# A change to a kernel

A Trainium2 kernel in raw Bass. Each change is traced through the code before it is run; then its result is given, and at the end why.

## The inputs

From the reference program:

~~~python
kernel_name = 'mk_seq_preln_d2_jaxref_r8_cf7c97'
~~~

The reference program's inputs, by name, type and shape:

~~~text
L0_attn_hidden_states: float32 [1, 1024, 512]
L0_attn_in_proj_w: float32 [10304, 512]
L0_attn_conv_weight: float32 [6144, 4]
L0_attn_conv_bias: float32 [6144]
L0_attn_dt_bias: float32 [64]
L0_attn_A_log: float32 [64]
L0_attn_D: float32 [64]
L0_attn_norm_weight: float32 [4096]
L0_attn_out_proj_w: float32 [512, 4096]
L0_ffn_gate_qweight: int32 [64, 1376]
L0_ffn_gate_scales: float32 [4, 1376]
L0_ffn_gate_qzeros: int32 [4, 172]
L0_ffn_gate_g_idx: int32 [512]
L0_ffn_up_qweight: int32 [64, 1376]
L0_ffn_up_scales: float32 [4, 1376]
L0_ffn_up_qzeros: int32 [4, 172]
L0_ffn_up_g_idx: int32 [512]
L0_ffn_down_qweight: int32 [172, 512]
L0_ffn_down_scales: float32 [10, 512]
L0_ffn_down_qzeros: int32 [10, 64]
L0_ffn_down_g_idx: int32 [1376]
L1_attn_Wq: float32 [512, 16, 32]
L1_attn_bq: float32 [16, 32]
L1_attn_Wk: float32 [512, 16, 8]
L1_attn_bk: float32 [16, 8]
L1_attn_Wv: float32 [512, 16, 8]
L1_attn_bv: float32 [16, 8]
L1_ffn_W_base: float32 [512, 512]
L1_ffn_b_base: float32 [512]
L1_ffn_W_router: float32 [8, 512]
L1_ffn_A: float32 [8, 16, 512]
L1_ffn_B: float32 [8, 512, 16]
~~~

## The kernel

This version passes the check below. Parts that the changes do not touch are left out, as marked.

~~~python
from contextlib import ExitStack
import numpy as np
import concourse.bass as bass
from concourse import mybir
F32 = mybir.dt.float32
F32R = mybir.dt.float32r
BF16 = mybir.dt.bfloat16
I32 = mybir.dt.int32
U32 = mybir.dt.uint32
ALU = mybir.AluOpType
ACT = mybir.ActivationFunctionType
AX = mybir.AxisListType
P = 128
L = 1024
D = 512
KT = D // P
HALF = L // 2
NC = L // P
CH = NC // 2
H = 64
HD = 64
G = 8
HG = H // G
GW = HG * HD
NS = 128
TAPS = 4
TILES = GW // P + 2
TB, TC = TILES - 2, TILES - 1
WT = TILES + KT + GW // P
RAW = 4
EPS = 1e-5
LOG_FLOOR = -87.0
PART = 3
# ... lines 34 to 36 left out
INTER = 1376
GRP = 128
NT = -(-INTER // P)
GU = D // GRP
GD = INTER // GRP
NI = NT * P
# ... lines 43 to 46 left out
def wait(eng, sem, count):
    if isinstance(count, int) and count <= 0:
        return
    eng.wait_ge(sem, count)
def at(eng, value):
    return value if isinstance(value, int) else eng.snap(value)
def three_pass(pe, out, lhs, rhs, k_tiles, lo_ready=None):
    for k in range(k_tiles):
        for n in range(2):
            pe.matmul(out, lhs(k)[0], rhs(k)[n], start=(k == 0 and n == 0), stop=False)
    if lo_ready:
        lo_ready()
    for k in range(k_tiles):
        last = pe.matmul(out, lhs(k)[1], rhs(k)[0], start=False, stop=(k == k_tiles - 1))
    return last
def mixer(nc, io, ctx, x_res, ident, mean_var2, rstd2, q_prep):
    def sb(name, shape, dt=F32):
        return ctx.enter_context(nc.sbuf_tensor(name, shape, dt))
    def pb(name):
        return ctx.enter_context(nc.psum_tensor(name, [P, 512], F32))
    def sem(name):
        return ctx.enter_context(nc.semaphore(name))
# ... lines 69 to 72 left out
    w_lo = sb("w_lo", [P, WT, 512], F32R)
# ... lines 74 to 90 left out
    gate = sb("gate", [P, GW])
# ... lines 92 to 107 left out
    mean_var = sb("mean_var", [P, NC, 2])
    rstd = sb("rstd", [P, NC])
# ... lines 110 to 187 left out
    def _(sp):
# ... lines 189 to 202 left out
        def load_w(g, w):
            row = at(sp, (g * WT + w) * P)
# ... lines 205 to 262 left out
    def _(pool):
# ... lines 264 to 302 left out
        def w_rest(g, w):
            n = g * WT + w
            pool.wait_ge(s_whi, n + 1)
            pool.tensor_tensor(w_lo[:, w, :], w_raw[:, w % RAW, :], w_hi[:, w, :].bitcast(F32), ALU.subtract)\
                .then_inc(s_wlo, 1)
# ... lines 308 to 323 left out
    def _(act):
# ... lines 325 to 333 left out
        def tile_in(T, g, j, bank=None):
# ... lines 335 to 337 left out
            act.activation(conv[:, j % 2, :], p[:], ACT.Identity, bias=conv_w[:, bass.ds(g, 1), j, TAPS],
                           scale=conv_w[:, bass.ds(g, 1), j, TAPS - 1]).then_inc(s_cin, 1)
# ... lines 340 to 400 left out
        act.activation(t_e, t_e, ACT.Exp, scale=-1.0).then_inc(dt_ac, 1)
# ... lines 402 to 405 left out
        act.activation(t_rem, t_r, ACT.Exp, scale=-1.0).then_inc(dt_ac, 1)
# ... lines 407 to 427 left out
    def _(ve):
        def tile_taps(T, g, j, hf, steps, bank=None):
# ... lines 430 to 459 left out
        def residual(m, c):
# ... lines 461 to 463 left out
            ve.scalar_tensor_tensor(out=x_res[:, c, :], in0=p_y[:], scalar=g_rstd[:, c % 2:c % 2 + 1],
                                    in1=x_res[:, c, :], op0=ALU.mult, op1=ALU.add).then_inc(s_res, 1)
        def w_rest(g, w):
            ve.wait_ge(s_whi, g * WT + w + 1)
            raw, hi, lo = w_raw[:, w % RAW, :], w_hi[:, w, :].bitcast(F32), w_lo[:, w, :]
            if w < TILES + KT:
                ve.tensor_tensor(lo, raw, hi, ALU.subtract).then_inc(s_wloo, 1)
            else:
                ve.scalar_tensor_tensor(out=lo, in0=raw, scalar=norm_w[:, bass.ds(g, 1), w - TILES - KT],
                                        in1=hi, op0=ALU.mult, op1=ALU.subtract).then_inc(s_wloo, 1)
        def row_stats(g, k):
            ve.wait_ge(s_res, g * NC + k + 1)
            ve.bn_stats(stats[:, k, :], x_res[:, k, :]).then_inc(l2_st, 1)
            ve.wait_ge(l2_st, k + 1)
            ve.bn_aggr(mean_var2[:, k, :], stats[:, k, :]).then_inc(l2_var, 1)
        def variance_of(chunks):
            ve.wait_ge(l2_var, NC - 1 if chunks.stop < NC else NC + 1)
            ve.tensor_scalar(rstd2[:, chunks], mean_var2[:, chunks, 1], EPS, None, ALU.add).then_inc(l2_var, 1)
        def small_operands():
# ... lines 483 to 491 left out
            ve.tensor_tensor(q_rest, q_raw, q_parts[0], ALU.subtract).then_inc(s_q_ve, 1)
            ve.tensor_scalar(q_zero1, q_zero4, 1.0, None, ALU.add).then_inc(s_q_ve, 1)
            ve.tensor_tensor(q_index_f[:], q_index_f[:], q_index, ALU.add).then_inc(s_q_ve, 1)
# ... lines 495 to 500 left out
            ve.tensor_tensor(q_rest, q_rest, q_parts[1], ALU.subtract).then_inc(s_q_ve, 1)
            ve.wait_ge(s_q_ve, 11)
            ve.tensor_copy(q_parts[2], q_rest).then_inc(s_q_ve, 1)
        def group(g, last):
# ... lines 505 to 509 left out
            ve.tensor_scalar(d_g[:], d_b[:, bass.ds(g * HG, HG)], 1.0, None, ALU.mult).then_inc(s_head, 1)
            for c in range(NC):
# ... lines 512 to 519 left out
                ve.tensor_tensor(gm, p_gb[:, 0:P], tri[:], ALU.mult).then_inc(s_gm, 1)
# ... lines 521 to 553 left out
                if c > 0:
                    ve.wait_ge(s_std, st)
                    ve.tensor_tensor(state[:], p_x[:], state_dec[:], ALU.add).then_inc(s_stu, 1)
# ... lines 557 to 564 left out
                if c > 0:
                    ve.wait_ge(s_txd, st)
                    ve.tensor_tensor(y[:, c % 2, :], y[:, c % 2, :], p_y[:], ALU.add).then_inc(s_y, 1)
                else:
# ... lines 569 to 571 left out
                    ve.tensor_tensor(y[:, c % 2, :], x_d[:], p_y[:], ALU.add).then_inc(s_y, 1)
# ... lines 573 to 575 left out
                ve.tensor_tensor(z[:], y[:, c % 2, :], gate[:], ALU.mult).then_inc(s_z, 1)
# ... lines 577 to 581 left out
        def ln_rest(c):
            ve.wait_ge(ln_hi, c + 1)
            ve.tensor_tensor(xn_lo[:, :, c * P:(c + 1) * P], (p_x, p_in)[c % 2][:].rearrange("p (k t) -> p k t", k=KT),
                             xn_hi[:, :, c * P:(c + 1) * P].bitcast(F32), ALU.subtract).then_inc(ln_lo, 1)
        for c in range(NC + 3):
            if c < NC:
                ve.wait_ge(s_x[c], 16)
                ve.bn_stats(stats[:, c, :], x_res[:, c, :]).then_inc(ln_st, 1)
            if 2 <= c < NC + 2:
                ve.wait_ge(ln_rs, c)
                wait(ve, ln_tr, c - 3)
                ve.tensor_scalar(xnt[:, c % 2, :], x_res[:, c - 2, :], mean_var[:, c - 2, 0:1],
                                 rstd[:, c - 2:c - 1], ALU.subtract, ALU.mult).then_inc(ln_xn, 1)
            if c < NC:
                ve.wait_ge(ln_st, c + 1)
                ve.bn_aggr(mean_var[:, c, :], stats[:, c, :]).then_inc(ln_var, 1)
            if 3 <= c:
                ln_rest(c - 3)
            if c < NC:
                ve.wait_ge(ln_var, 2 * c + 1)
                ve.tensor_scalar(rstd[:, c:c + 1], mean_var[:, c, 1:2], EPS, None, ALU.add).then_inc(ln_var, 1)
            if c == CH:
                ve.wait_ge(s_const, 16 * 6)
            if c == CH + 1:
# ... lines 606 to 610 left out
                ve.memset(t_mask[:, 0:HALF:P], 0.0).then_inc(s_split_dt, 1)
        for a in range(2):
            rows = slice(a * H, (a + 1) * H)
# ... lines 614 to 617 left out
        ve.tensor_scalar(t_w, t_e, 1.0, None, ALU.add).then_inc(dt_ve, 1)
        ve.wait_ge(dt_ve, 5)
        ve.tensor_scalar(t_dt, t_w, -1.0, None, ALU.add).then_inc(dt_ve, 1)
        ve.tensor_scalar(t_v, t_v, 0.0, None, ALU.max).then_inc(dt_ve, 1)
        ve.wait_ge(dt_ve, 7)
        ve.tensor_tensor(t_dt, t_e, t_dt, ALU.subtract).then_inc(dt_ve, 1)
        ve.wait_ge(dt_ve, 8)
        ve.wait_ge(dt_ac, 5)
        ve.tensor_tensor(t_dt, t_dt, t_rem, ALU.mult).then_inc(s_split_dt, 1)
        ve.wait_ge(s_split_dt, 3)
        ve.tensor_tensor(t_dt, t_dt, t_r, ALU.add).then_inc(dt_ve, 1)
        ve.tensor_scalar(head_c[:, 2:3], head_c[:, 3:4], -1.0, None, ALU.mult).then_inc(dt_ve, 1)
        ve.wait_ge(dt_ve, 10)
        ve.tensor_tensor(t_dt, t_dt, t_v, ALU.add).then_inc(ln_st, 1)
        ve.wait_ge(ln_st, NC + 1)
        ve.tensor_scalar(t_a, t_dt, head_c[:, 2:3], LOG_FLOOR, ALU.mult, ALU.max).then_inc(ln_st, 1)
        ve.wait_ge(ln_st, NC + 2)
        ve.wait_ge(s_split_dt, 2)
        ve.tensor_tensor_scan(t_cum, t_mask, t_a, 0.0, ALU.mult, ALU.add).then_inc(ln_st, 1)
        ve.wait_ge(ln_st, NC + 3)
        cum_c = t_cum.rearrange("p (c t) -> p c t", t=P)
        ve.tensor_tensor(t_rem.rearrange("p (c t) -> p c t", t=P), cum_c[:, :, P - 1:P].broadcast_to([P, CH, P]),
                         cum_c, ALU.subtract).then_inc(dt_ve, 1)
        ve.tensor_copy(t_parts[0], t_cum).then_inc(dt_ve, 1)
        ve.wait_ge(dt_ve, 12)
        ve.tensor_tensor(t_r, t_cum, t_parts[0], ALU.subtract).then_inc(ln_st, 1)
# ... lines 644 to 646 left out
        ve.tensor_tensor(t_parts[2], t_r, t_parts[1], ALU.subtract).then_inc(dt_ve, 1)
# ... lines 648 to 656 left out
        ve.tensor_tensor(dtw_t[:], dtw_t[:], dt_t[:], ALU.mult).then_inc(dt_ve, 1)
# ... lines 658 to 670 left out
    def _(pe):
        def conv_tile(T, g, j, hf, bank=None):
            if bank is None:
                if bank_of(j) is p_tile:
                    wait(pe, s_tap, tapped(g, hf, {2: 1, 4: 3}.get(j, j)))
# ... lines 676 to 680 left out
            three_pass(pe, (bank_of(j) if bank is None else bank)[:],
                       lambda k: (w_hi[:, j, k * P:(k + 1) * P], w_lo[:, j, k * P:(k + 1) * P]),
                       lambda k: (xn_hi[:, k, half_cols(hf)], xn_lo[:, k, half_cols(hf)]), KT).then_inc(s_prj, 1)
# ... lines 684 to 688 left out
        def gate_product(m, c):
            wait(pe, s_sg, m)
            cs = slice(c * P, (c + 1) * P)
            three_pass(pe, p_gate[:], lambda k: (xn_hi[:, k, cs], xn_lo[:, k, cs]),
                       lambda k: (w_hi[:, TILES + k, :], w_lo[:, TILES + k, :]), KT).then_inc(s_gate, 1)
# ... lines 694 to 706 left out
        def group(g, last):
            for c in range(NC):
# ... lines 709 to 729 left out
                for _, tg, j, hf in left:
                    pe.wait_ge(s_tap, tapped(tg, hf, j) + TAPPED[hf])
# ... lines 732 to 782 left out
        for src, dst in ((t_dt, p_gate), (t_cum, p_y), (t_rem, p_gb), (None, p_d0)):
            for b in range(CH):
                rows_c = src[:, b * P:(b + 1) * P] if src is not None \
                    else t_cum[:, (b + 1) * P - 1:(b + 1) * P].broadcast_to([P, P])
                mm = pe.transpose(dst[:, b * P:(b + 1) * P], rows_c, ident[:])
# ... lines 788 to 795 left out
        group(0, False)
        with pe.Fori(1, G - 1) as g:
            group(g, False)
# ... lines 799 to 805 stand in the diff
        return ctx.enter_context(nc.psum_tensor(name, [P, 512], F32))
    def sem(name):
        return ctx.enter_context(nc.semaphore(name))
# ... lines 809 to 822 stand in the diff
    zp_gu = sb("zp_gu", [GU, 8, 2 * NI // 8], BF16)
    zp_d = sb("zp_d", [P, 8, D // 8], BF16)
# ... lines 825 to 833 stand in the diff
    f_gu, f_d, f_shift, f_scales, f_scales_d, f_hot = (
        sem(f"f_{k}") for k in ("gu", "d", "shift", "scales", "scales_d", "hot"))
# ... lines 836 to 843 stand in the diff
    def is_last(t):
        return isinstance(t, int) and t == LAST_T
    def dest(wd, w, t, m):
        return wd[:, bass.ds(t, 1), :].rearrange("p a n -> p (a n)") if m == 2 else w[:, m, :]
    def both_tiles(eng, tile):
        tile(0, 0)
        tile(1, 1)
        with eng.Fori(1, NT // 2) as i:
# ... lines 852 to 854 left out
    def half_of(hf):
        return slice(hf * HALF, (hf + 1) * HALF)
    @block.sync
# ... lines 858 to 865 stand in the diff
        sp.dma_start(sc_gu[:], q_prep["sc_gu"].rearrange("k p n -> (k p n)").rearrange("(r n) -> r n", n=2 * NI))\
            .then_inc(f_scales, 16)
        sp.dma_start(zp_gu[:], q_prep["zp_gu"].rearrange("p n -> (p n)").rearrange("(i g n) -> g i n", i=8, g=GU))\
            .then_inc(f_scales, 16)
        sp.dma_start(shift[:], io["shift"]).then_inc(f_shift, 16)
        for m in range(2):
            load_q(0, m)
        sp.dma_start(gi_d0, index["gi_d"][:, 0:L].broadcast_to([PART * GD, L])).then_inc(f_d, 16)
        sp.dma_start(gi_d1, index["gi_d"][:, L:NI].broadcast_to([PART * GD, NI - L])).then_inc(f_d, 16)
        sp.wait_ge(f_zero, 3)
        sp.dma_start(sc_d[0:PART * GD, :], q_prep["sc_d"].rearrange("k p n -> (k p n)")
                     .rearrange("(r n) -> r n", n=D)).then_inc(f_scales_d, 16)
        sp.dma_start(zp_d[0:GD, :, :], q_prep["zp_d"].rearrange("p n -> (p n)").rearrange("(i g n) -> g i n", i=8, g=GD))\
            .then_inc(f_scales_d, 16)
# ... lines 880 to 888 stand in the diff
            pool.wait_ge(s_hi, 3 * t + m + 1)
            pool.tensor_tensor(w_lo[:, m, :], wf[:, slot, :], w_hi[:, m, :].bitcast(F32), ALU.subtract)\
                .then_inc(s_lo, 1)
        for a in (sc_d, zp_d, hot_d):
# ... lines 893 to 902 stand in the diff
        def round_w(t, m, slot):
            u = 3 * t + m
            act.wait_ge(s_wf, u + 1)
# ... lines 906 to 915 stand in the diff
                           ACT.Copy).then_inc(ln_hi, 1)
            if c == CH:
# ... lines 918 to 948 stand in the diff
                             ALU.subtract, ALU.mult).then_inc(ln_xn, 1)
        def norm_rest(c):
            ve.wait_ge(ln_hi, c + 1)
            ve.tensor_tensor(xn_lo[:, :, c * P:(c + 1) * P], p_n[c][:].rearrange("p (k t) -> p k t", k=KT),
                             xn_hi[:, :, c * P:(c + 1) * P].bitcast(F32), ALU.subtract).then_inc(ln_lo, 1)
# ... lines 954 to 971 left out
        norm_rest(CH + 3)
        dequant(0, 1, 1)
        ve.wait_ge(f_d, 32)
# ... lines 975 to 985 stand in the diff
                             dest(wd_hi, w_hi, t, 2).bitcast(F32), ALU.subtract).then_inc(s_lod, 1)
# ... lines 987 to 999 stand in the diff
            inner(t, 0)
            if not is_last(t):
                dequant(t + 1, 1, odd)
# ... lines 1003 to 1005 left out
    def _(pe):
        def spread(t, m, slot):
            u = 3 * t + m
            wait(pe, s_wf, u - 1)
            if m == 2:
                rows_t = bass.ds(t * P, P)
                pe.matmul(p_z[slot][:], hot_d[:, rows_t], zp_d[:].rearrange("g i n -> g n i"), start=True, stop=True)
                pe.matmul(p_s[slot][:], hot_d[:, rows_t], sc_d[:], start=True, stop=True).then_inc(s_dq, 1)
# ... lines 1014 to 1023 left out
        def product(t, m, hf):
            p, done = ((p_g, s_g), (p_u, s_u))[m]
            wait(pe, (s_ga, s_h)[m], 2 * t + hf - 1)
            if hf == 0:
                pe.wait_ge(s_hi, 3 * t + m + 1)
            three_pass(pe, p[hf][:],
                       lambda k: (w_hi[:, m, k * P:(k + 1) * P], w_lo[:, m, k * P:(k + 1) * P]),
                       lambda k: (xn_hi[:, k, half_of(hf)], xn_lo[:, k, half_of(hf)]), KT,
                       (lambda: pe.wait_ge(s_lo, 2 * t + m + 1)) if hf == 0 else None).then_inc(done, 1)
# ... lines 1033 to 1066 left out
DH = 16
HQ = 32
HK = 8
REP = HQ // HK
QW = DH * HK
KVW = DH * HK
QKV = QW + 2 * KVW
D_VE_SCORE, D_VE_VALUE = 10, 11
E = 8
# ... lines 1076 to 1089 stand in the diff
    qkv_hi, qkv_lo = sb("qkv_hi", [P, KT, QKV], F32R), sb("qkv_lo", [P, KT, QKV], F32R)
# ... lines 1091 to 1100 stand in the diff
    b_base = sb("b_base_rows", [P, D])
    rows2, rows3 = sb("rows2", [P, D]), sb("rows3", [P, D])
    qkv = sb("qkv", [P, QKV])
    s = sb("scores", [P, DH, DH])
    mx = sb("score_max", [P, DH])
    den = sb("score_sum", [P, DH])
    o = sb("att_out", [P, DH, HK])
    st2, st3 = sb("t_st2", [P, 6]), sb("t_st3", [P, 6])
    mv2, mv3 = sb("t_mv2", [P, 2]), sb("t_mv3", [P, 2])
    rs2, rs3 = sb("t_rs2", [P, 2]), sb("t_rs3", [P, 2])
# ... lines 1111 to 1117 stand in the diff
    hw = sb("hw", [P, ER])
# ... lines 1119 to 1133 stand in the diff
    s_store = sem("t_store")
    def flat(ap):
        return ap.rearrange("p a b -> p (a b)")
    def x_tile(c):
        return x_res[:, bass.ds(c, 1), :].rearrange("p a n -> p (a n)")
    def score_product(eng, d0, d1):
        n = d1 - d0
        q = qkv[:, d0 * HK:d1 * HK].rearrange("p (d h) -> p d h", h=HK).unsqueeze(2).broadcast_to([P, n, DH, HK])
        k = qkv[:, QW:QW + KVW].rearrange("p (e h) -> p e h", h=HK).unsqueeze(1).broadcast_to([P, n, DH, HK])
        o4 = prod[:, d0 * DH * HK:d1 * DH * HK].rearrange("p (d e h) -> p d e h", e=DH, h=HK)
        return eng.tensor_tensor(o4, q, k, ALU.mult)
# ... lines 1145 to 1150 left out
    def weights():
        return ((qkv_hi[:, :, 0:QW], qkv_lo[:, :, 0:QW], wq_sum[:]),
                (qkv_hi[:, :, QW:], qkv_lo[:, :, QW:], wkv_raw[:]),
                (wa_hi[:], wa_lo[:], wa_raw[:]),
                (wl_hi[:], wl_lo[:], wl_raw[:]),
                (flat(wb_hi[:]), flat(wb_lo[:]), prod[:]))
    def pipeline(step, first=0):
        for i in range(first, NC + 3):
            step(i)
    def live(c):
        return not isinstance(c, int) or 0 <= c < NC
# ... lines 1162 to 1169 stand in the diff
        sp.dma_start(b_base[:], io["b_base"].broadcast_to([P, D])).then_inc(w_in[2], 16)
        sp.dma_start(flat(wa_raw[:]), io["wa"]).then_inc(w_in[3], 16)
# ... lines 1172 to 1178 stand in the diff
        pipeline(step)
        sp.wait_ge(s_store, 16 * NC)
    @block.gpsimd
# ... lines 1182 to 1196 stand in the diff
                pool.wait_ge(a_exp, c + 1)
                pool.wait_ge(v_den, 4 * c + 3)
                value_product(pool, D_VE_VALUE, DH).then_inc(g_m2, 1)
            if live(b):
# ... lines 1201 to 1208 stand in the diff
                pool.wait_ge(v_n3, c + 1)
                pool.tensor_tensor(x_tile(c), x_tile(c), b_base[:], ALU.add).then_inc(g_xb, 1)
            if i < NC:
                pool.wait_ge(v_ln2, 3 * (i + 1))
                wait(pool, a_rows2, i)
                pool.tensor_tensor(rs2[:, 1:2], rs2[:, 0:1], m_half[:], ALU.pow).then_inc(g_rs2, 1)
                pool.wait_ge(g_rs2, 3 * i + 1)
                pool.tensor_tensor(shift2[:, 0:1], mv2[:, 0:1], rs2[:, 1:2], ALU.mult).then_inc(g_rs2, 1)
                pool.wait_ge(g_rs2, 3 * i + 2)
                pool.tensor_tensor(shift2[:, 1:2], zero[:], shift2[:, 0:1], ALU.subtract).then_inc(g_rs2, 1)
            if live(b):
                pool.wait_ge(v_qkv, b + 1)
# ... lines 1221 to 1235 stand in the diff
            if n == 1:
                act.wait_ge(w_in[1], 16)
            if n == 2:
                act.wait_ge(w_in[3], 32)
            if n == 4:
                act.wait_ge(w_wb, 16)
# ... lines 1242 to 1249 stand in the diff
                wait(act, g_lo2, b)
                if b == 0:
                    act.wait_ge(w_lo_s, 1)
                act.activation(flat(n2_raw[:]), p_t2[:], ACT.Copy).then_inc(a_n2, 1)
                act.activation(flat(n2_hi[:]), p_t2[:], ACT.Copy).then_inc(a_n2, 1)
            if live(d):
                act.wait_ge(s_t4, d + 1)
                wait(act, s_dl, d)
                act.activation(hw_hi[:], p_t4[:, 0:P], ACT.Copy).then_inc(a_hw, 1)
            if live(c):
                act.wait_ge(s_t3, c + 1)
                wait(act, s_c, c)
                act.activation(flat(n3_hi[:]), p_t3[:], ACT.Copy).then_inc(a_n3, 1)
            if live(i):
                act.wait_ge(g_rs2, 3 * (i + 1))
                wait(act, s_t2, i)
# ... lines 1266 to 1272 stand in the diff
                act.activation(flat(s[:]), flat(s[:]), ACT.Exp, scale=1.0 / float(np.sqrt(DH))).then_inc(a_exp, 1)
        pipeline(step)
    @block.vector
    def _(ve):
        ve.wait_ge(w_in[0], 16)
        ve.tensor_reduce(flat(wq_sum[:]), prod[:].rearrange("p (n r) -> p n r", r=REP), AX.X, ALU.add).then_inc(w_sum, 1)
        ve.wait_ge(w_in[2], 64)
        ve.tensor_reduce(b_qkv[:, 0:QW], bq_raw[:].rearrange("p (n r) -> p n r", r=REP), AX.X, ALU.add)\
            .then_inc(w_sum, 1)
        def layer_stats(x, st, mv, rs, count, c):
            ve.bn_stats(st[:], x).then_inc(count, 1)
            ve.wait_ge(count, 3 * c + 1)
            ve.bn_aggr(mv[:], st[:]).then_inc(count, 1)
            ve.wait_ge(count, 3 * c + 2)
# ... lines 1287 to 1293 stand in the diff
                value_product(ve, 0, D_VE_VALUE).then_inc(v_att, 1)
                ve.wait_ge(v_den, 4 * (c + 1))
                ve.reciprocal(den[:], den[:]).then_inc(v_att, 1)
                ve.wait_ge(v_att, 3 * c + 2)
                ve.wait_ge(g_m2, c + 1)
                ve.tensor_reduce(flat(o[:]), prod[:].rearrange("p (n e) -> p n e", e=DH), AX.X, ALU.add)\
                    .then_inc(v_att, 1)
            if live(d):
                ve.wait_ge(a_hw, d + 1)
                ve.tensor_tensor(hw_lo[:], p_t4[:, 0:P], hw_hi[:].bitcast(F32), ALU.subtract).then_inc(v_lo4, 1)
            if live(c):
                ve.wait_ge(v_att, 3 * (c + 1))
                ve.tensor_tensor(o[:], o[:], den[:].unsqueeze(2).broadcast_to([P, DH, HK]), ALU.mult).then_inc(v_x3, 1)
                ve.wait_ge(v_x3, 2 * c + 1)
                x = x_tile(c).rearrange("p (n r) -> p n r", r=REP)
# ... lines 1309 to 1320 stand in the diff
            if live(c):
                ve.wait_ge(a_n3, c + 1)
                ve.tensor_tensor(flat(n3_lo[:]), p_t3[:], flat(n3_hi[:]).bitcast(F32), ALU.subtract).then_inc(v_lo3, 1)
            if live(d):
                ve.wait_ge(s_dl, d + 1)
                ve.wait_ge(g_xb, d + 1)
                wait(ve, s_store, 16 * d)
                ve.tensor_tensor(out_t[:], x_tile(d), p_c[:], ALU.add).then_inc(v_fin, 1)
            if live(b):
                ve.wait_ge(s_b, b + 1)
                wait(ve, v_att, 3 * b)
                ve.tensor_tensor(qkv[:], p_b[:, 0:QKV], b_qkv[:], ALU.add).then_inc(v_qkv, 1)
# ... lines 1333 to 1345 stand in the diff
                ve.wait_ge(g_m1, b + 1)
                ve.tensor_reduce(flat(s[:]), prod[:].rearrange("p (n h) -> p n h", h=HK), AX.X, ALU.add).then_inc(v_den, 1)
                ve.wait_ge(v_den, 4 * b + 1)
                ve.tensor_reduce(mx[:], s[:], AX.X, ALU.max).then_inc(v_den, 1)
                ve.wait_ge(v_den, 4 * b + 2)
                ve.tensor_tensor(s[:], s[:], mx[:].unsqueeze(2).broadcast_to([P, DH, DH]), ALU.subtract)\
                    .then_inc(v_den, 1)
# ... lines 1353 to 1365 stand in the diff
                                 w8b[:].unsqueeze(2).broadcast_to([P, E, RANK]), ALU.mult).then_inc(v_hw, 1)
        step(0)
        hi, lo, raw = weights()[-1]
        ve.wait_ge(w_hi_s, len(weights()))
        ve.tensor_tensor(lo, raw, hi.bitcast(F32), ALU.subtract).then_inc(w_lo_b, 1)
        ve.wait_ge(w_lo_b, 1)
        pipeline(step, 1)
# ... lines 1373 to 1379 stand in the diff
                                   stop=(k == NT - 1 and n == 2))
            return mm
# ... lines 1382 to 1388 stand in the diff
            b, c, d = i - 1, i - 2, i - 3
            if live(i) and i > 0:
                down(i, NT_FIRST, NT_FIRST + (NT - NT_FIRST) // 2)
            if live(b):
                pe.wait_ge(a_rows2, b + 1)
                wait(pe, a_n2, 2 * b)
                for k in range(KT):
                    mm = pe.transpose(p_t2[:, k * P:(k + 1) * P], rows2[:, k * P:(k + 1) * P], ident[:])
                mm.then_inc(s_t2, 1)
            if live(i) and i > 0:
                down(i, NT_FIRST + (NT - NT_FIRST) // 2, NT).then_inc(s_a, 1)
            if live(d):
                pe.wait_ge(v_hw, 2 * (d + 1))
                wait(pe, v_lo4, d)
                pe.transpose(p_t4[:, 0:P], hw[:], ident[:]).then_inc(s_t4, 1)
            if live(b):
                pe.wait_ge(a_n2, 2 * (b + 1))
# ... lines 1406 to 1408 left out
                three_pass(pe, p_b[:, 0:QKV], lambda k: (n2_hi[:, k, :], n2_lo[:, k, :]),
                           lambda k: (qkv_hi[:, k, :], qkv_lo[:, k, :]), KT,
                           lambda: pe.wait_ge(g_lo2, b + 1)).then_inc(s_b, 1)
            if live(d):
                pe.wait_ge(a_hw, d + 1)
# ... lines 1414 to 1425 left out
            if live(c):
                pe.wait_ge(a_n3, c + 1)
# ... lines 1428 to 1431 left out
                three_pass(pe, p_r[:, 0:ER + E], lambda k: (n3_hi[:, k, :], n3_lo[:, k, :]),
                           lambda k: (wa_hi[:, k, :], wa_lo[:, k, :]), KT,
                           lambda: pe.wait_ge(v_lo3, c + 1)).then_inc(s_r, 1)
                wait(pe, v_fin, c)
                for k in range(KT):
# ... lines 1437 to 1445 stand in the diff
        def sb(ctx, name, shape, dt=F32):
            return ctx.enter_context(nc.sbuf_tensor(name, shape, dt))
        x_res = sb(outer, "x_res", [P, NC, D])
        ident = sb(outer, "identity", [P, P])
        mean_var = sb(outer, "mean_var2", [P, NC, 2])
        rstd = sb(outer, "rstd2", [P, NC])
        q_prep = {k: nc.dram_tensor(f"q_{k}", shape, dt, kind="Internal").ap() for k, shape, dt in (
            ("sc_gu", [PART, P, NSC], BF16), ("sc_d", [PART, P, NSD], BF16), ("zp_gu", [P, NSC], BF16),
            ("zp_d", [P, NSD], BF16), ("gi_gu", [P, NGI], F32), ("gi_d", [P, NGD], F32))}
# ... lines 1455 to 1467 stand in the diff
    wi = f["L0_attn_in_proj_w"]
    inner = H * HD
    gate, x, b, c, dt = np.split(wi, np.cumsum([inner, inner, G * NS, G * NS]), axis=0)
# ... lines 1471 to 1475 left out
    gw = gate.reshape(G, GW, KT, P).transpose(0, 2, 3, 1)
    ow = f["L0_attn_out_proj_w"].reshape(D, G, GW // P, P).transpose(1, 2, 3, 0)
# ... lines 1478 to 1537 left out
    io = {k: nc.dram_tensor(k, a.shape, mybir.dt.from_np(a.dtype), kind="ExternalInput").ap()
          for k, a in arrays.items()}
# ... lines 1540 to 1543 left out
~~~

## The check

Each version is built for the chip and then run in the instruction-level simulator with its race detector on. The run must end, and the outputs must be finite and agree with the reference within bounds. A version can fail by a data race, a semaphore race, a deadlock, NaN or inf, wrong values, a read of memory that it has not written, or a refusal by the build. The simulator fills memory that was never written with NaN and refuses most reads of bytes that still belong to an earlier tile.

## Change 1, to the kernel above

~~~diff
--- before.py
+++ after.py
@@ -799,7 +799,7 @@
         group(G - 1, True)
         z_transpose(LAST)
         out_product(LAST)
-def swiglu_up(nc, io, ctx, x_res, h, wd_hi, wd_lo, ident, mean_var, rstd, q_prep):
+def swiglu_up(nc, io, ctx, x_res, h_hi, h_ring, h_rows, h_put, wd_hi, wd_lo, ident, mean_var, rstd, q_prep, early):
     def sb(name, shape, dt=F32):
         return ctx.enter_context(nc.sbuf_tensor(name, shape, dt))
     def pb(name):
@@ -809,14 +809,12 @@
     xn_hi = sb("f_xn_hi", [P, KT, L], F32R)
     xn_lo = sb("f_xn_lo", [P, KT, L], F32R)
     q = sb("q_words", [P, 3, 512], I32)
-    q4 = sb("q4", [P, 2, 512], I32)
-    wz = sb("wz", [P, 2, 512])
     wf = sb("wf", [P, 2, 512])
     w_hi = sb("f_w_hi", [P, 2, 512], F32R)
     w_lo = sb("f_w_lo", [P, 2, 512], F32R)
-    g_th = sb("g_th", [P, 2, HALF])
     g_act = sb("g_act", [P, 2, HALF])
-    rows = sb("f_rows", [P, 2, D])
+    h_lo = sb("h_rest", [P, 2, HALF], F32R)
+    rows = h_lo.bitcast(F32)
     shift = sb("q_shift", [P, 1], I32)
     sc_gu = sb("sc_gu_parts", [PART * GU, 2 * NI], BF16)
     sc_d = sb("sc_d_parts", [P, D], BF16)
@@ -825,9 +823,9 @@
     hot_gu = sb("hot_gu", [PART * GU, 2 * D], BF16)
     hot_d = sb("hot_d", [P, NI], BF16)
     row_of = sb("row_groups", [PART * GD, 2])
-    gi_gu = wz[0:PART * GU, :, :].rearrange("p a n -> p (a n)")
+    gi_gu = wf[0:PART * GU, :, :].rearrange("p a n -> p (a n)")
     gi_d0 = g_act[0:PART * GD, :, :].rearrange("p a n -> p (a n)")
-    gi_d1 = g_th[0:PART * GD, 0, 0:NI - L]
+    gi_d1 = sb("gi_d1", [PART * GD, NI - L])[:]
     p_z, p_s, p_g, p_u = ([pb(f"p_{k}{i}") for i in range(2)] for k in "zsgu")
     p_n = p_g + p_u + p_u + p_u
     f_zero = sem("f_zero")
@@ -836,8 +834,9 @@
     ln_xn, ln_tr, ln_hi, ln_lo = (sem(f"fln_{k}") for k in "abcd")
     s_q = [sem(f"f_q{m}") for m in range(3)]
     s_dq, s_g, s_u = (sem(f"f_pe_{k}") for k in ("dq", "g", "u"))
-    s_unp, s_wz, s_wf, s_ga, s_h = (sem(f"f_ve_{k}") for k in ("unp", "wz", "wf", "ga", "h"))
-    s_hi, s_th, s_lo, s_lod = sem("f_act_hi"), sem("f_act_th"), sem("f_pool_lo"), sem("f_ve_lod")
+    s_unp, s_wz, s_wf, s_h = (sem(f"f_ve_{k}") for k in ("unp", "wz", "wf", "h"))
+    s_hi, s_ga, s_hh, s_lo, s_lod = sem("f_act_hi"), sem("f_act_ga"), sem("f_act_hh"), sem("f_pool_lo"), sem("f_ve_lod")
+    s_hl = [sem("f_pool_hl0"), sem("f_pool_hl1")]
     q_rows = io["q"].rearrange("u p n -> (u p) n")
     block = ctx.enter_context(nc.Block())
     LAST_T = NT - 1
@@ -858,8 +857,14 @@
     def _(sp):
         def load_q(t, m):
             row = at(sp, (3 * t + m) * P)
-            wait(sp, s_unp, 3 * t + m - 2)
+            wait(sp, s_wz, 3 * t + m - 2)
             sp.dma_start(q[:, m, :], q_rows[bass.ds(row, P), :]).then_inc(s_q[m], 16)
+        def put_h(t, hf):
+            sp.wait_ge(s_hl[hf], (2 - hf) * (t + 1))
+            row = at(sp, t * P)
+            c0 = 2 * P if hf == 0 else 0
+            sp.dma_start(h_rows[bass.ds(row, P), hf * HALF + c0:(hf + 1) * HALF], h_lo[:, hf, c0:].bitcast(F32))\
+                .then_inc(h_put[hf], 16)
         index = {k: q_prep[k].rearrange("p n -> (p n)").unsqueeze(0) for k in ("gi_gu", "gi_d")}
         sp.dma_start(row_of[:], io["row_of"]).then_inc(f_gu, 16)
         sp.dma_start(gi_gu, index["gi_gu"].broadcast_to([PART * GU, 2 * D])).then_inc(f_gu, 16)
@@ -880,9 +885,17 @@
         load_q(0, 2)
         for m in range(3):
             load_q(1, m)
+        for dst, src, s_in in early:
+            sp.dma_start(dst, src).then_inc(s_in, 16)
         with sp.Fori(2, NT) as t:
-            for m in range(3):
-                load_q(t, m)
+            load_q(t, 0)
+            load_q(t, 1)
+            put_h(t - 2, 0)
+            put_h(t - 2, 1)
+            load_q(t, 2)
+        for t in range(NT - 2, NT):
+            put_h(t, 0)
+            put_h(t, 1)
     @block.gpsimd
     def _(pool):
         def rest(t, m, slot):
@@ -893,10 +906,25 @@
             pool.memset(a[:], 0.0).then_inc(f_zero, 1)
         rest(0, 0, 0)
         rest(0, 1, 1)
+        def h_rest(t, hf, dst, c0, n):
+            pool.tensor_tensor(dst, g_act[:, hf, c0:c0 + n].rearrange("p (s k) -> p s k", k=P),
+                               h_hi[:, bass.ds(t, 1), hf * HALF + c0:hf * HALF + c0 + n]
+                               .rearrange("p a (s k) -> p (a s) k", k=P).bitcast(F32), ALU.subtract)\
+                .then_inc(s_hl[hf], 1)
+        def stage(hf, c0):
+            return h_lo[:, hf, c0:].rearrange("p (s k) -> p s k", k=P)
         def tile(t, odd):
             if not is_last(t):
                 rest(t + 1, 0, 1 - odd)
+            pool.wait_ge(s_hh, 2 * t + 1)
+            h_rest(t, 0, h_ring[:, :, bass.ds(t, 1), :].rearrange("p s a k -> p (s a) k"), 0, 2 * P)
+            wait(pool, h_put[0], 16 * t)
+            h_rest(t, 0, stage(0, 2 * P), 2 * P, HALF - 2 * P)
+            if not is_last(t):
                 rest(t + 1, 1, odd)
+            pool.wait_ge(s_hh, 2 * t + 2)
+            wait(pool, h_put[1], 16 * t)
+            h_rest(t, 1, stage(1, 0), 0, HALF)
         both_tiles(pool, tile)
     @block.scalar
     def _(act):
@@ -906,10 +934,14 @@
             if m < 2:
                 wait(act, (s_g, s_u)[m], 2 * t)
             act.activation(dest(wd_hi, w_hi, t, m), wf[:, slot, :], ACT.Copy).then_inc(s_hi, 1)
-        def tanh(t, hf):
+        def silu(t, hf):
             act.wait_ge(s_g, 2 * t + hf + 1)
-            wait(act, s_ga, 2 * t + hf - 1)
-            act.activation(g_th[:, hf, :], p_g[hf][:], ACT.Tanh, scale=0.5).then_inc(s_th, 1)
+            wait(act, s_hl[hf], (2 - hf) * t)
+            act.activation(g_act[:, hf, :], p_g[hf][:], ACT.Silu).then_inc(s_ga, 1)
+        def h_round(t, hf):
+            act.wait_ge(s_h, 2 * t + hf + 1)
+            act.activation(h_hi[:, bass.ds(t, 1), half_of(hf)].rearrange("p a t -> p (a t)"), g_act[:, hf, :], ACT.Copy)\
+                .then_inc(s_hh, 1)
         for c in range(NC):
             act.wait_ge(ln_tr, c + 1)
             act.activation(xn_hi[:, :, c * P:(c + 1) * P], p_n[c][:].rearrange("p (k t) -> p k t", k=KT),
@@ -918,31 +950,35 @@
                 round_w(0, 0, 0)
         round_w(0, 1, 1)
         def tile(t, odd):
+            if not (isinstance(t, int) and t == 0):
+                h_round(t - 1, 1)
             round_w(t, 2, odd)
-            tanh(t, 0)
-            tanh(t, 1)
+            silu(t, 0)
+            silu(t, 1)
             if not is_last(t):
                 round_w(t + 1, 0, 1 - odd)
+            h_round(t, 0)
+            if not is_last(t):
                 round_w(t + 1, 1, odd)
+            else:
+                h_round(t, 1)
         both_tiles(act, tile)
     @block.vector
     def _(ve):
         def dequant(t, m, slot):
             u = 3 * t + m
             ve.wait_ge(s_q[m], 16 * (t + 1))
-            wait(ve, s_wz, u - 1)
-            ve.tensor_scalar(q4[:, slot, :], q[:, m, :], shift[:, 0:1], 15, ALU.logical_shift_right,
+            ve.tensor_scalar(q[:, m, :], q[:, m, :], shift[:, 0:1], 15, ALU.logical_shift_right,
                              ALU.bitwise_and).then_inc(s_unp, 1)
             ve.wait_ge(s_dq, u + 1)
             ve.wait_ge(s_unp, u + 1)
-            wait(ve, s_wf, u - 1)
-            ve.tensor_tensor(wz[:, slot, :], q4[:, slot, :], p_z[slot][:], ALU.subtract).then_inc(s_wz, 1)
-            ve.wait_ge(s_wz, u + 1)
             if m == 1:
                 wait(ve, s_lod, t)
             else:
                 wait(ve, s_lo, 2 * t + m // 2)
-            ve.tensor_tensor(wf[:, slot, :], wz[:, slot, :], p_s[slot][:], ALU.mult).then_inc(s_wf, 1)
+            ve.tensor_tensor(wf[:, slot, :], q[:, m, :], p_z[slot][:], ALU.subtract).then_inc(s_wz, 1)
+            ve.wait_ge(s_wz, u + 1)
+            ve.tensor_tensor(wf[:, slot, :], wf[:, slot, :], p_s[slot][:], ALU.mult).then_inc(s_wf, 1)
         def norm_rows(c):
             wait(ve, ln_tr, c - 1)
             ve.tensor_scalar(rows[:, c % 2, :], x_res[:, c, :], mean_var[:, c, 0:1], rstd[:, c:c + 1],
@@ -975,11 +1011,6 @@
         ve.wait_ge(f_zero, 3)
         one_hot(gi_d0, hot_d[0:PART * GD, 0:L], 1)
         one_hot(gi_d1, hot_d[0:PART * GD, L:NI], 1)
-        def gate(t, hf):
-            ve.wait_ge(s_th, 2 * t + hf + 1)
-            wait(ve, s_h, 2 * t + hf - 1)
-            ve.scalar_tensor_tensor(out=g_act[:, hf, :], in0=g_th[:, hf, :], scalar=1.0, in1=p_g[hf][:],
-                                    op0=ALU.add, op1=ALU.mult).then_inc(s_ga, 1)
         def down_rest(t, slot):
             ve.wait_ge(s_hi, 3 * t + 3)
             ve.tensor_tensor(wd_lo[:, bass.ds(t, 1), :].rearrange("p a n -> p (a n)"), wf[:, slot, :],
@@ -987,13 +1018,9 @@
         def inner(t, hf):
             ve.wait_ge(s_u, 2 * t + hf + 1)
             ve.wait_ge(s_ga, 2 * t + hf + 1)
-            ve.scalar_tensor_tensor(out=h[:, bass.ds(t, 1), half_of(hf)].rearrange("p a t -> p (a t)"),
-                                    in0=g_act[:, hf, :], scalar=0.5, in1=p_u[hf][:],
-                                    op0=ALU.mult, op1=ALU.mult).then_inc(s_h, 1)
+            ve.tensor_tensor(g_act[:, hf, :], p_u[hf][:], g_act[:, hf, :], ALU.mult).then_inc(s_h, 1)
         def tile(t, odd):
             dequant(t, 2, odd)
-            gate(t, 0)
-            gate(t, 1)
             down_rest(t, odd)
             if not is_last(t):
                 dequant(t + 1, 0, 1 - odd)
@@ -1076,14 +1103,13 @@
 RANK = 16
 ER = E * RANK
 LORA_SCALE = 2.0
-def token_tiles(nc, io, ctx, x_res, h, wd_hi, wd_lo, ident):
+def token_tiles(nc, io, ctx, x_res, h_hi, h_ring, h_rows, h_put, wd_hi, wd_lo, ident, prod, wkv_raw, w_in):
     def sb(name, shape, dt=F32):
         return ctx.enter_context(nc.sbuf_tensor(name, shape, dt))
     def pb(name):
         return ctx.enter_context(nc.psum_tensor(name, [P, 512], F32))
     def sem(name):
         return ctx.enter_context(nc.semaphore(name))
-    h_hi, h_lo = sb("h_hi", [P, 2, NT, P], F32R), sb("h_lo", [P, 2, NT, P], F32R)
     n2_hi, n2_lo = sb("n2_hi", [P, KT, P], F32R), sb("n2_lo", [P, KT, P], F32R)
     n3_hi, n3_lo = sb("n3_hi", [P, KT, P], F32R), sb("n3_lo", [P, KT, P], F32R)
     hw_hi, hw_lo = sb("hw_hi", [P, P], F32R), sb("hw_lo", [P, P], F32R)
@@ -1091,10 +1117,8 @@
     wb_hi, wb_lo = sb("wb_hi", [P, KT, D], F32R), sb("wb_lo", [P, KT, D], F32R)
     wa_hi, wa_lo = sb("wa_hi", [P, KT, ER + E], F32R), sb("wa_lo", [P, KT, ER + E], F32R)
     wl_hi, wl_lo = sb("wl_hi", [P, D], F32R), sb("wl_lo", [P, D], F32R)
-    prod = sb("prod", [P, DH * DH * HK])
     wq_sum = sb("wq_sum", [P, KT, QW])
     n2_raw = wq_sum
-    wkv_raw = sb("wkv_raw", [P, KT, 2 * KVW])
     wa_raw = sb("wa_raw", [P, KT, ER + E])
     wl_raw = sb("wl_raw", [P, D])
     b_qkv = sb("b_qkv", [P, QKV])
@@ -1111,7 +1135,7 @@
     shift2 = sb("t_shift2", [P, 2])
     zero = sb("t_zero", [P, 1])
     m_half = sb("t_m_half", [P, 1])
-    lg, m8, w8, w8b, expert = (sb(f"route_{k}", [P, E]) for k in ("lg", "m8", "w8", "w8b", "iota"))
+    m8, w8, w8b, expert = (sb(f"route_{k}", [P, E]) for k in ("m8", "w8", "w8b", "iota"))
     i8 = sb("route_i8", [P, E], U32)
     sel = sb("route_sel", [P, 2])
     rt = sb("route_rt", [P, 3])
@@ -1119,15 +1143,15 @@
     out_t = sb("out_t", [P, D])
     bq_raw = out_t
     p_a, p_t2, p_t3, p_t4, p_b, p_c, p_r = (pb(f"t_p_{k}") for k in ("a", "t2", "t3", "t4", "b", "c", "r"))
-    w_in = [sem(f"t_in{k}") for k in range(4)]
+    s_hl = [sem("t_hl0"), sem("t_hl1")]
     w_wb, w_sum, w_hi_s, w_lo_s, w_lo_b, c_pool = (
         sem(f"t_{k}") for k in ("wb", "sum", "whi", "wlo", "wlob", "cpool"))
     s_a, s_t2, s_t3, s_t4, s_b, s_r, s_c, s_dl = (
         sem(f"t_pe_{k}") for k in ("a", "t2", "t3", "t4", "b", "r", "c", "dl"))
-    a_h, a_n2, a_n3, a_hw, a_exp, a_rt, a_rows2 = (
-        sem(f"t_act_{k}") for k in ("h", "n2", "n3", "hw", "exp", "rt", "rows2"))
-    g_h, g_lo2, g_m1, g_m2, g_rs2, g_rs3, g_xb = (
-        sem(f"t_pool_{k}") for k in ("h", "lo2", "m1", "m2", "rs2", "rs3", "xb"))
+    a_n2, a_n3, a_hw, a_exp, a_rt, a_rows2 = (
+        sem(f"t_act_{k}") for k in ("n2", "n3", "hw", "exp", "rt", "rows2"))
+    g_lo2, g_m1, g_m2, g_rs2, g_rs3, g_xb = (
+        sem(f"t_pool_{k}") for k in ("lo2", "m1", "m2", "rs2", "rs3", "xb"))
     v_add, v_ln2, v_qkv, v_m1, v_den, v_att, v_x3, v_ln3, v_n3, v_lo3, v_rt, v_hw, v_lo4, v_fin = (
         sem(f"t_ve_{k}") for k in ("add", "ln2", "qkv", "m1", "den", "att", "x3", "ln3",
                                    "n3", "lo3", "rt", "hw", "lo4", "fin"))
@@ -1162,8 +1186,6 @@
     block = ctx.enter_context(nc.Block())
     @block.sync
     def _(sp):
-        sp.dma_start(prod[:], io["wq"]).then_inc(w_in[0], 16)
-        sp.dma_start(flat(wkv_raw[:]), io["wkv"]).then_inc(w_in[1], 16)
         sp.dma_start(bq_raw[:], io["bq"].broadcast_to([P, DH * HQ])).then_inc(w_in[2], 16)
         sp.dma_start(b_qkv[:, QW:], io["bkv"].broadcast_to([P, 2 * KVW])).then_inc(w_in[2], 16)
         sp.dma_start(expert[:], io["expert"].broadcast_to([P, E])).then_inc(w_in[2], 16)
@@ -1172,7 +1194,15 @@
         sp.dma_start(wl_raw[:], io["wl"]).then_inc(w_in[3], 16)
         sp.wait_ge(w_sum, 1)
         sp.dma_start(prod[:], io["wb"]).then_inc(w_wb, 16)
+        def load_h(c):
+            for hf in range(2):
+                sp.wait_ge(h_put[hf], 16 * NT)
+            wait(sp, s_a, c - 1)
+            sp.dma_start(h_ring[:, c % 2, :, :].bitcast(F32), h_rows.rearrange("(t p) n -> p t n", p=P)[:, :, c * P:(c + 1) * P])\
+                .then_inc(s_hl[c % 2], 16)
         def step(i):
+            if 0 < i < NC - 1:
+                load_h(i + 1)
             if live(i - 3):
                 sp.wait_ge(v_fin, i - 2)
                 sp.dma_start(io["out"][bass.ds((i - 3) * P, P), :], out_t[:]).then_inc(s_store, 16)
@@ -1182,15 +1212,12 @@
     def _(pool):
         pool.memset(m_half[:], -0.5).then_inc(c_pool, 1)
         pool.memset(zero[:], 0.0).then_inc(c_pool, 1)
-        def h_rest(c):
-            pool.wait_ge(a_h, c + 1)
-            pool.tensor_tensor(h_lo[:, c % 2, :, :], h[:, :, c * P:(c + 1) * P], h_hi[:, c % 2, :, :].bitcast(F32), ALU.subtract)\
-                .then_inc(g_h, 1)
-        h_rest(0)
-        h_rest(1)
-        for n, (hi, lo, raw) in enumerate(weights()[:-1]):
+        def w_rest(n):
+            hi, lo, raw = weights()[n]
             pool.wait_ge(w_hi_s, n + 1)
             pool.tensor_tensor(lo, raw, hi.bitcast(F32), ALU.subtract).then_inc(w_lo_s, 1)
+        w_rest(0)
+        w_rest(1)
         def step(i):
             b, c = i - 1, i - 2
             if live(c):
@@ -1201,8 +1228,6 @@
                 pool.wait_ge(a_n2, 2 * (b + 1))
                 pool.tensor_tensor(flat(n2_lo[:]), flat(n2_raw[:]), flat(n2_hi[:]).bitcast(F32), ALU.subtract)\
                     .then_inc(g_lo2, 1)
-            if 0 < i < NC - 1:
-                h_rest(i + 1)
             if live(c):
                 pool.wait_ge(v_ln3, 3 * (c + 1))
                 pool.tensor_tensor(rs3[:, 1:2], rs3[:, 0:1], m_half[:], ALU.pow).then_inc(g_rs3, 1)
@@ -1221,15 +1246,13 @@
                 wait(pool, v_att, 3 * b)
                 score_product(pool, D_VE_SCORE, DH).then_inc(g_m1, 1)
         pool.wait_ge(c_pool, 2)
+        step(0)
+        w_rest(2)
+        w_rest(3)
         pool.wait_ge(w_in[2], 64)
-        pipeline(step)
+        pipeline(step, 1)
     @block.scalar
     def _(act):
-        def h_round(c):
-            wait(act, s_a, c - 1)
-            act.activation(h_hi[:, c % 2, :, :], h[:, :, c * P:(c + 1) * P], ACT.Copy).then_inc(a_h, 1)
-        h_round(0)
-        h_round(1)
         for n, (hi, lo, raw) in enumerate(weights()):
             if n == 0:
                 act.wait_ge(w_sum, 1)
@@ -1242,8 +1265,6 @@
             act.activation(hi, raw, ACT.Copy).then_inc(w_hi_s, 1)
         def step(i):
             b, c, d = i - 1, i - 2, i - 3
-            if 0 < i < NC - 1:
-                h_round(i + 1)
             if live(b):
                 act.wait_ge(s_t2, b + 1)
                 wait(act, s_b, b)
@@ -1266,7 +1287,7 @@
                 act.activation(rows2[:], x_tile(i), ACT.Identity, scale=rs2[:, 1:2], bias=shift2[:, 1:2])\
                     .then_inc(a_rows2, 1)
             if live(c):
-                act.wait_ge(v_rt, 8 * c + 2)
+                act.wait_ge(v_rt, 7 * c + 1)
                 act.activation(rt[:, 0:1], m8[:, 0:1], ACT.Exp, scale=-1.0, bias=m8[:, 1:2]).then_inc(a_rt, 1)
             if live(b):
                 act.wait_ge(v_den, 4 * b + 3)
@@ -1287,7 +1308,7 @@
             ve.tensor_scalar(rs[:, 0:1], mv[:, 1:2], EPS, None, ALU.add).then_inc(count, 1)
         def step(i):
             b, c, d = i - 1, i - 2, i - 3
-            k = 8 * c
+            k = 7 * c
             if live(c):
                 ve.wait_ge(a_exp, c + 1)
                 ve.tensor_reduce(den[:], s[:], AX.X, ALU.add).then_inc(v_den, 1)
@@ -1309,12 +1330,13 @@
                 ve.tensor_tensor(x, x, flat(o[:]).unsqueeze(2).broadcast_to([P, QW, REP]), ALU.add).then_inc(v_x3, 1)
                 ve.wait_ge(v_x3, 2 * (c + 1))
                 layer_stats(x_tile(c), st3, mv3, rs3, v_ln3, c)
+            if live(i):
+                ve.wait_ge(s_a, i + 1)
+                ve.tensor_tensor(x_tile(i), x_tile(i), p_a[:], ALU.add).then_inc(v_add, 1)
+            if live(c):
                 ve.wait_ge(g_rs3, c + 1)
                 wait(ve, s_t3, c)
                 ve.tensor_scalar(rows3[:], x_tile(c), mv3[:, 0:1], rs3[:, 1:2], ALU.subtract, ALU.mult).then_inc(v_n3, 1)
-            if live(i):
-                ve.wait_ge(s_a, i + 1)
-                ve.tensor_tensor(x_tile(i), x_tile(i), p_a[:], ALU.add).then_inc(v_add, 1)
             if live(i):
                 ve.wait_ge(v_add, i + 1)
                 layer_stats(x_tile(i), st2, mv2, rs2, v_ln2, i)
@@ -1333,13 +1355,12 @@
                 ve.wait_ge(v_qkv, b + 1)
                 score_product(ve, 0, D_VE_SCORE).then_inc(v_m1, 1)
             if live(c):
+                lg = p_r[:, ER:ER + E]
                 ve.wait_ge(s_r, c + 1)
-                ve.tensor_copy(lg[:], p_r[:, ER:ER + E]).then_inc(v_rt, 1)
+                ve.max(m8[:], lg).then_inc(v_rt, 1)
                 ve.wait_ge(v_rt, k + 1)
-                ve.max(m8[:], lg[:]).then_inc(v_rt, 1)
+                ve.max_index(i8[:], m8[:], lg).then_inc(v_rt, 1)
                 ve.wait_ge(v_rt, k + 2)
-                ve.max_index(i8[:], m8[:], lg[:]).then_inc(v_rt, 1)
-                ve.wait_ge(v_rt, k + 3)
                 ve.tensor_copy(sel[:], i8[:, 0:2]).then_inc(v_rt, 1)
             if live(b):
                 ve.wait_ge(v_m1, b + 1)
@@ -1353,13 +1374,13 @@
             if live(c):
                 ve.wait_ge(a_rt, c + 1)
                 ve.tensor_scalar(rt[:, 1:2], rt[:, 0:1], 1.0, None, ALU.add).then_inc(v_rt, 1)
-                ve.wait_ge(v_rt, k + 5)
+                ve.wait_ge(v_rt, k + 4)
                 ve.reciprocal(rt[:, 2:3], rt[:, 1:2]).then_inc(v_rt, 1)
                 ve.tensor_scalar(w8b[:], expert[:], sel[:, 1:2], rt[:, 0:1], ALU.is_equal, ALU.mult).then_inc(v_rt, 1)
-                ve.wait_ge(v_rt, k + 7)
+                ve.wait_ge(v_rt, k + 6)
                 ve.scalar_tensor_tensor(out=w8[:], in0=expert[:], scalar=sel[:, 0:1], in1=w8b[:],
                                         op0=ALU.is_equal, op1=ALU.add).then_inc(v_rt, 1)
-                ve.wait_ge(v_rt, k + 8)
+                ve.wait_ge(v_rt, k + 7)
                 ve.tensor_scalar(w8b[:], w8[:], rt[:, 2:3], LORA_SCALE, ALU.mult, ALU.mult).then_inc(v_hw, 1)
                 ve.wait_ge(v_hw, 2 * c + 1)
                 ve.tensor_tensor(hw[:].rearrange("p (e r) -> p e r", e=E), p_r[:, 0:ER].rearrange("p (e r) -> p e r", e=E),
@@ -1373,7 +1394,7 @@
     @block.tensor
     def _(pe):
         def down(i, k0, k1):
-            hi, lo = h_hi[:, i % 2, :, :], h_lo[:, i % 2, :, :]
+            hi, lo = h_hi[:, :, i * P:(i + 1) * P], h_ring[:, i % 2, :, :]
             for k in range(k0, k1):
                 for n, (x, w) in enumerate(((hi, wd_hi), (hi, wd_lo), (lo, wd_hi))):
                     mm = pe.matmul(p_a[:], x[:, k, :], w[:, k, :], start=(k == 0 and n == 0),
@@ -1382,7 +1403,7 @@
         NT_FIRST = 3
         def down_start(i):
             if live(i):
-                pe.wait_ge(g_h, i + 1)
+                wait(pe, s_hl[i % 2], 16 * (i // 2))
                 wait(pe, v_add, i)
                 down(i, 0, NT_FIRST)
         def step(i):
@@ -1437,9 +1458,8 @@
                     for n, (x, w) in enumerate(((n3_hi, wb_hi), (n3_hi, wb_lo), (n3_lo, wb_hi))):
                         mm = pe.matmul(p_c[:], x[:, k, :], w[:, k, :], start=(k == 0 and n == 0), stop=False)
                 mm.then_inc(s_c, 1)
-        pe.wait_ge(a_h, 1)
-        three_pass(pe, p_a[:], lambda k: (h_hi[:, 0, k, :], h_lo[:, 0, k, :]),
-                   lambda k: (wd_hi[:, k, :], wd_lo[:, k, :]), NT, lambda: pe.wait_ge(g_h, 1)).then_inc(s_a, 1)
+        three_pass(pe, p_a[:], lambda k: (h_hi[:, k, 0:P], h_ring[:, 0, k, :]),
+                   lambda k: (wd_hi[:, k, :], wd_lo[:, k, :]), NT).then_inc(s_a, 1)
         pipeline(step)
 def program(nc, io):
     with ExitStack() as outer:
@@ -1455,13 +1475,21 @@
         with ExitStack() as ctx:
             mixer(nc, io, ctx, x_res, ident, mean_var, rstd, q_prep)
         with ExitStack() as held:
-            h = sb(held, "h", [P, NT, L])
+            h_hi = sb(held, "h_hi", [P, NT, L], F32R)
+            h_ring = sb(held, "h_ring", [P, 2, NT, P], F32R)
+            h_rows = nc.dram_tensor("h_lo_rows", [NT * P, L], F32, kind="Internal").ap()
+            h_put = [held.enter_context(nc.semaphore(f"h_put{hf}")) for hf in range(2)]
+            w_in = [held.enter_context(nc.semaphore(f"t_in{k}")) for k in range(4)]
+            prod = sb(held, "prod", [P, DH * DH * HK])
+            wkv_raw = sb(held, "wkv_raw", [P, KT, 2 * KVW])
+            early = ((prod[:], io["wq"], w_in[0]), (wkv_raw[:].rearrange("p a b -> p (a b)"), io["wkv"], w_in[1]))
             wd_hi = sb(held, "wd_hi", [P, NT, D], F32R)
             wd_lo = sb(held, "wd_lo", [P, NT, D], F32R)
             with ExitStack() as ctx:
-                swiglu_up(nc, io, ctx, x_res, h, wd_hi, wd_lo, ident, mean_var, rstd, q_prep)
+                swiglu_up(nc, io, ctx, x_res, h_hi, h_ring, h_rows, h_put, wd_hi, wd_lo, ident, mean_var, rstd,
+                          q_prep, early)
             with ExitStack() as ctx:
-                token_tiles(nc, io, ctx, x_res, h, wd_hi, wd_lo, ident)
+                token_tiles(nc, io, ctx, x_res, h_hi, h_ring, h_rows, h_put, wd_hi, wd_lo, ident, prod, wkv_raw, w_in)
 def layouts(v):
     f = {k: np.ascontiguousarray(np.asarray(a)) for k, a in v.items()}
     io = {"x": f["L0_attn_hidden_states"].reshape(L, D)}
~~~

### Trace

1. The diff, in order.
- `swiglu_up` signature: `h` gives way to `h_hi`, `h_ring`, `h_rows`, `h_put`, `early`.
- Buffers: `q4`, `wz`, `g_th` go. `h_lo` [P,2,HALF] comes, with `rows` as its F32 view. `gi_gu` moves to `wf`; `gi_d1` gets its own tensor.
- Semaphores: `s_th` goes; `s_hh` and `s_hl[2]` come; `s_ga` moves to ScalarE.
- SP: `load_q` waits on `s_wz`; `put_h` and the early loads are added.
- GpSimd: `h_rest` into `h_ring` or `h_lo`.
- ScalarE: `silu` and `h_round`.
- VectorE: `dequant` works in place on `q` and `wf`; `gate` is removed; `inner` writes `g_act`.
- `token_tiles`: `load_h` by DMA, `s_hl`, `w_rest` split, `lg` in PSUM, `v_rt` step 7, the add moved before `rows3`, `down` reading `h_hi`/`h_ring`.
- `program`: the held tensors and semaphores.

2. Space. NT = 11 and NI = 1408. Held: `h_hi` 45056, `h_ring` 11264, `prod` 8192, `wkv_raw` 4096, `wd_hi` and `wd_lo` 45056, in all 113664 bytes. Outer: 16384 + 512 + 64 + 32 = 16992. `swiglu_up`: xn pair 32768, `q` 6144, five 4096 buffers 20480, scales and zero points 13312, hot tables 4864, `gi_d1` 1536, small ones about 12; about 79116. The total is about 209772 against about 208 KiB. It fits by about 3 KB. In `token_tiles` the total shrinks.

3. `dequant`. Slots run as u % 2. Unit u = 3t+2 overwrites the wf of (t,0) and waits `s_lo` 2t+1. Unit 3t overwrites (t-1,1) and waits 2t. Unit 3t+1 overwrites (t-1,2) and waits `s_lod` t. These waits now stand before the subtract, the first write of `wf`. The second op waits `s_wz` u+1. Can a load overwrite `q` too early? `load_q(t,m)` waits `s_wz` 3(t-1)+m+1, which is the subtract of the former tile. Closed.

4. Borrowed memory. `gi_gu` in `wf` is read by the one-hot before spread (0,0) can use `hot_gu`, and the first write follows `s_dq` 1. `gi_d0` lies in `g_act`, whose first writer is now ScalarE. Does silu(0,0) outrun the one-hot? ScalarE first runs `round_w(0,2,0)`, which waits `s_wf` 3. VectorE gives that in tile 0, after the one-hots on its FIFO queue. Closed. `rows` and `h_lo` share bytes, but the staging needs `s_hh`, which needs products that need all the transposes.

5. The h chain. silu(t,hf) waits `s_hl[hf]` at (2-hf)t: hf 0 gets two increments a tile, hf 1 one. At t=5 the values are 10 and 5, all of tile 4's rests. `inner` waits `s_u` and `s_ga` 2t+hf+1; `h_round` waits `s_h`; `h_rest` waits `s_hh` 2t+1 or 2t+2. The product's wait `s_ga` 2t+hf-1 now counts `silu`, the last reader of p_g. Staging waits `h_put[hf]` 16t, so the former put has read `h_lo`. At t=10 ScalarE does `h_round(10,1)` in its else branch, so the count ends at 22.

6. Is there a deadlock? SP at t=2 waits `s_wz` 4 and 5, then put_h(0,0) needs `s_hl[0]` 2 and put_h(0,1) needs `s_hl[1]` 1, then load_q(2,2). The put of tile 0 needs `h_round(0,1)`, at the head of ScalarE tile 1, and `inner(0,1)`; neither needs q of tile 2. GpSimd's rest(1,1) follows `h_rest(0,0)`, whose `h_round(0,0)` stands before `round_w(1,1)`. At t=6, silu(6,1) needs GpSimd tile 5, which needs put_h(4,1), in SP trip 6 behind `s_wz` 17, given in VectorE tile 4. At the end trips 2..10 put tiles 0..8 and the tail puts 9 and 10. No cycle.

7. The ring. Tokens 0..255 go straight to `h_ring` as [P,2,128], and the rest go through `h_rows`. `load_h(c)` for c=2..7 waits both `h_put` at 176 and `s_a` c-1, so slot c%2 is free. PE waits `s_hl[i%2]` at 16(i//2): 0 for i=1, 16 for 2 and 3, 48 for 6 and 7. One load per slot is in flight. DRAM write before read is closed by 176.

8. Routing. max 1, max_index 2, sel 3, rt 4, reciprocal 5, w8b 6, w8 7. The waits k+1, k+2, k+4, k+6, k+7 match, and ScalarE's 7c+1 means the max. The index pair reads PSUM, and its two inputs are exempt from the one-PSUM-input rule in the Trainium skill's PSUM page. `w_in[2]` gets four increments, 64. The moved add waits only on `s_a`, which does not need n3 of that step. `w_rest` keeps its order 0..3, and step(0) needs none of it.

9. Operands. `inner` takes one PSUM input; GpSimd touches only SBUF; Silu is in the Trainium skill's list for ScalarE. `h_lo.bitcast` is called on the tensor rather than on a slice; no line shows whether that is accepted.

10. The end of `swiglu_up`. `put_h(10,0)` and `put_h(10,1)` are the last SP instructions, and no engine in that Block waits for `h_put` 176. `h_lo` is then freed. Which tensor of the next scope lies there, with stacked allocation? `h_lo` starts at 32768+6144+4×4096 = 55296 above the held tensors. In `token_tiles` the sums are: n2, n3, hw 9216; qkv 21504; wb 37888; wa 42240; wl 46336; wq_sum 48384; wa_raw 50560; wl_raw 52608; b_qkv 54144; b_base 56192; rows2 58240. The puts read 56320..57344 and 57344..59392. `b_base` just misses them; `rows2` lies over both.

11. What orders the first write of `rows2` after the puts' reads? ScalarE writes it at step 0, after `g_rs2` 3, from `v_ln2`, `v_add`, `s_a` 1 and the first `three_pass`, which has no `h_put` wait. The full `h_put` count is first awaited in `load_h(2)`, at SP step 1. ScalarE also waits `w_wb`, a later DMA of SP, but the Trainium skill's DMA page says completion is not FIFO per issuing engine; it does say that, within one queue of one DMA engine, a later descriptor's completion guarantees earlier reads are finished, so the bytes are probably safe in practice. `rows3` is ordered through s_hl, down(2) and the add. Whether the Block's exit joins outstanding DMAs is not printed.

12. Weighing. Counts, loops, space and routing close. What stays open is the DMA read of `h_lo` by the last puts against the write of `rows2` in the next scope, with no semaphore between them. If the exit barrier covers only engines, the race detector meets it on any schedule. The forecast is a data race, with a pass nearly as likely.

Verdict before the run: it fails with a data race (chance of passing: 48 in 100).

### Result

The version passed the check. It also gave the right result on a Trainium2 chip.

## Why change 1 passed

A near version failed with a data race:

~~~text
RaceCondition: Single-core race (core 0)
WRITE(f_w_lo) without proper synchronization with prior op READ(f_w_lo) which is DVE instruction #1382, but this WRITE is only synchronized with DVE instructions through #1380.
Prior Instruction I-6755 : DVE TensorScalarPtr out=[dt.bfloat16@hot_d_set+1024:[[1408, 30], [1, 384]]] in=[dt.float32@f_w_lo_set+512:[[1024, 30], [1, 384]], dt.float32@row_groups_set+1:[[2, 30], [1, 1]]] op0=AluOpType.is_equal reverse0=False op1=AluOpType.bypass reverse1=False apply_transpose=False is_tensor_scalar_addr=False is_scalar_tensor_tensor=False is_tensor_tensor_scan=False negate_second_output=False  update:S[f_hot]++1
[cut]
~~~

From that version to this one:

~~~diff
--- before.py
+++ after.py
@@ -826,5 +826,5 @@
     gi_gu = wf[0:PART * GU, :, :].rearrange("p a n -> p (a n)")
     gi_d0 = g_act[0:PART * GD, :, :].rearrange("p a n -> p (a n)")
-    gi_d1 = w_lo[0:PART * GD, 1, 0:NI - L].bitcast(F32)
+    gi_d1 = sb("gi_d1", [PART * GD, NI - L])[:]
     p_z, p_s, p_g, p_u = ([pb(f"p_{k}{i}") for i in range(2)] for k in "zsgu")
     p_n = p_g + p_u + p_u + p_u
@@ -1144,5 +1144,5 @@
     bq_raw = out_t
     p_a, p_t2, p_t3, p_t4, p_b, p_c, p_r = (pb(f"t_p_{k}") for k in ("a", "t2", "t3", "t4", "b", "c", "r"))
-    s_hl = sem("t_hl")
+    s_hl = [sem("t_hl0"), sem("t_hl1")]
     w_wb, w_sum, w_hi_s, w_lo_s, w_lo_b, c_pool = (
         sem(f"t_{k}") for k in ("wb", "sum", "whi", "wlo", "wlob", "cpool"))
@@ -1200,5 +1200,5 @@
             wait(sp, s_a, c - 1)
             sp.dma_start(h_ring[:, c % 2, :, :].bitcast(F32), h_rows.rearrange("(t p) n -> p t n", p=P)[:, :, c * P:(c + 1) * P])\
-                .then_inc(s_hl, 16)
+                .then_inc(s_hl[c % 2], 16)
         def step(i):
             if 0 < i < NC - 1:
@@ -1404,5 +1404,5 @@
         def down_start(i):
             if live(i):
-                wait(pe, s_hl, 16 * (i - 1))
+                wait(pe, s_hl[i % 2], 16 * (i // 2))
                 wait(pe, v_add, i)
                 down(i, 0, NT_FIRST)
~~~

The place closest to breaking is the scratch for the one-hot tables. `gi_gu` and `gi_d0` still borrow working buffers, while `gi_d1 = sb("gi_d1", [PART * GD, NI - L])[:]` has bytes of its own.

The near version put `gi_d1` in `w_lo` slot 1. The message's read of `f_w_lo_set+512`, 30 partitions by 384 columns, updating `f_hot`, fits `one_hot(gi_d1, hot_d[0:PART * GD, L:NI], 1)`. The unnamed write is likely GpSimd's `rest(0, 1, 1)`. It waits `s_hi` 2, which comes from `round_w(0, 1, 1)`, which waits `s_wf` 2, the end of `dequant(0, 1, 1)`. VectorE issues that before both one-hots, so the wait covers nothing after it. That matches "only synchronized with DVE instructions through #1380" against a read at #1382.

The deciding rule, from the message and the code, is that a wait orders only what precedes the increment it meets. The separate tensor, 384 × 4 = 1536 bytes per partition, leaves nothing to order.

`gi_d0` survives in `g_act` because `silu(0, 0)` follows `round_w(0, 2, 0)`, which waits `s_wf` 3; VectorE gives that in `tile(0, 0)`, after the one-hots.

The trace in hindsight. Step 12 went wrong. The byte ranges of step 10 recount correctly, but step 12 said the last puts and `rows2` had "no semaphore between them". Step 11 already held the answer: ScalarE passes `act.wait_ge(w_wb, 16)` before its steps write `rows2`, and that DMA follows the puts on SP.

The Trainium skill's DMA page says that, within one queue of one engine, a completed later descriptor means earlier ones have finished reading. The puts and the `prod` load each span 128 partitions, so likely all 16 engines take part in both, and the full 16 covers every put's read. Step 11 cited that rule and called the bytes probably safe, but set against it the sentence about completion not being FIFO, whose example is a later DMA on fewer engines; step 12 then dropped the rule. Which edge the detector used is not shown.

Step 4 tested `gi_gu` and `gi_d0` but never asked why `gi_d1` left the borrowed buffers. Step 8's exemption is unneeded: `m8` is in SBUF, so only `lg` comes from PSUM.

To carry over. When setup data borrows a working buffer, check that the first working write waits, directly or through other engines, on an increment by the last setup read or by a later compute instruction of its engine, not merely by an earlier instruction of the same engine. For a DMA's source reuse, look for a later completion on the same queue and the same engines before calling it unordered.
